# A change to a kernel

A Trainium2 kernel in raw Bass. Each change is traced through the code before it is run; then its result is given, and at the end why.

## The inputs

The reference program's inputs, by name, type and shape:

~~~text
x: float32 [32, 64, 256]
ctx_2048: float32 [32, 64, 256]
g_xattn: float32 [1]
g_ffn: float32 [1]
L0_xattn_gamma: float32 []
L0_ffn_router_weight: float32 [16, 256]
L0_ffn_router_bias: float32 [16]
L0_ffn_gate_up_proj: float32 [16, 256, 512]
L0_ffn_gate_up_proj_bias: float32 [16, 512]
L0_ffn_down_proj: float32 [16, 256, 256]
L0_ffn_down_proj_bias: float32 [16, 256]
~~~

## The kernel

This version passes the check below. Parts that the changes do not touch are left out, as marked.

~~~python
from contextlib import ExitStack
import concourse.bass as bass
from concourse import mybir
F32 = mybir.dt.float32
BF16 = mybir.dt.bfloat16
U32 = mybir.dt.uint32
I32 = mybir.dt.int32
ALU = mybir.AluOpType
ACT = mybir.ActivationFunctionType
AX = mybir.AxisListType
IndexOnAxis = bass.IndirectOffsetOnAxis
P = 128
EPS = 1e-5
ALPHA = 1.702
LIMIT = 7.0
HEADS = 8
TOPK = 4
MROW = 96
MB_PARTS = 3
def flamingo_gated_kernel(nc, x, ctx_in, g_xattn, g_ffn, gamma, router_w, router_b,
                          gate_up, gate_up_b, down, down_b, out):
    NB, CH, L = x.shape
    DH = CH // HEADS
    E, H, F2 = gate_up.shape
    D = F2 // 2
    TOK = NB * CH
    NT = TOK // P
    PAIRS = 2 * HEADS
    HC = H // P
    SCALE = float(DH) ** -0.5
    NPROD = 6
    STK = NPROD * DH
    REGION = P + TOK
    ROWS = E * REGION + P
    YSLOTS = 12
    PW = H + E
    MT = TOK * TOPK // P + E
    MWORDS = MT // 4 + 1
    SKIP = 2 * TOK * TOPK
    assert (P, L, MT % 4) == (2 * CH, H, 0)
    x_rows = x.rearrange("b c l -> (b c) l")
    ctx_rows = ctx_in.rearrange("b c l -> (b c) l")
    out_rows = out.rearrange("b c l -> (b c) l")
    stacks = nc.dram_tensor("stacks", [NT, 2 * NPROD, P, L], BF16, kind="Internal").ap()
    att_raw = nc.dram_tensor("att_raw", [NB * 2, P, L], F32, kind="Internal").ap()
    rden_dram = nc.dram_tensor("rden_dram", [NB * HEADS, L], F32, kind="Internal").ap()
    xd = nc.dram_tensor("xd", [ROWS, PW], F32, kind="Internal").ap()
    yd = nc.dram_tensor("yd", [TOPK * TOK, H], F32, kind="Internal").ap()
    with ExitStack() as stack:
        def sb(name, shape, dt):
            return stack.enter_context(nc.sbuf_tensor(name, shape, dt))
        def sem(name):
            return stack.enter_context(nc.semaphore(name))
        bank = [stack.enter_context(nc.psum_tensor(f"bank{i}", [P, 512], F32)) for i in range(8)]
        S1, ST = bank[0:2], bank[2:4]
        PV, MVB, HB, RB = bank[4:8]
        GU, XTB, ATB, YB = bank[0:2], bank[2], bank[3], bank[4:6]
        wgu = sb("wgu", [P, E, HC, F2], F32)
        wdn = sb("wdn", [P, E, HC, H], F32)
        xs = sb("xs", [P, NT, L], F32)
# ... lines 61 to 63 left out
        stk = area[:, 4096:12288].bitcast(BF16).rearrange("p (s two j l) -> p s two j l", s=4, two=2, j=HEADS)
# ... lines 65 to 68 left out
        vt = work[:, 4096:5120].rearrange("p (s c j v) -> p s c j v", s=2, c=2, j=PAIRS)
# ... lines 70 to 105 left out
        zpay = sb("zpay", [P, PW], F32)
        wr = sb("wr", [P, HC, E], F32)
# ... lines 108 to 118 left out
        seen = sb("seen", [P, 2, E], BF16)
# ... lines 120 to 123 left out
        gates = sb("gates", [P, 3], F32)
        minus_half = sb("minus_half", [P, 1], F32)
        ident = sb("ident", [P, P], F32)
        identb = sb("identb", [P, P], BF16)
        before = sb("before", [P, P], BF16)
        ones = sb("ones", [P, P], BF16)
        iota_i = work[:, 0:3 * TOPK * E].bitcast(I32).rearrange("p (n k e) -> p n k e", n=3, k=TOPK)
        iota_f = sb("iota_f", [P, 3, TOPK, E], F32)
        e_iota, k_base, e_region = iota_f[:, 0], iota_f[:, 1], iota_f[:, 2, 0]
        tok_i = sb("tok_i", [P, NT], I32)
        tok_f = sb("tok_f", [P, NT], F32)
# ... lines 135 to 137 left out
        cnt, tiles_of, ends, begins, base, started, done, held = (sb(n, [P, E], F32) for n in
            ("cnt", "tiles_of", "ends", "begins", "base", "started", "done", "held"))
# ... lines 140 to 145 left out
        tab_word = sb("tab_word", [1, MWORDS], I32)
        idxc = sb("idxc", [P, 4], U32)
        names = """passed x_in small_in w_in bias_in consts gates_ready wr_T wr_ready
            stats1 var1 var2 rstd1 q_ready k1_ready q1_ready kr_ready rem_ready k2_ready q2_ready split_ready stats1_link
            scores scores_T max_ready exp_ready pv_ready mpart_ready mpart_link m_T m_T_copied
            v_T v_T_copied o_copied rden_ready x1_ready x1_link stats2 stats2_link rstd2 h_ready h_T
            h_T_copied logits route_link route1 ranks route2 scattered counts table_link tile_rows_ready tile_rows_T table_ready stacks_set zpay_set late_link late_consts
            x_T x_T_copied gu_ready act_T act_T_copied y_ready y_copied biased gate_ready sig_ready act_link
            act_ready dest_ready wts_link wts_ready exp_w fin_ready rd_out zero_in x_in_late setup_link sum_link pow_link""".split()
        S = {n: sem(n) for n in names}
        parts_out = [sem(f"parts_out{i}") for i in range(2)]
        stk_in = [sem(f"stk_in{i}") for i in range(4)]
        mrow_in = [sem(f"mrow_in{i}") for i in range(4)]
        cs_in = [sem(f"cs_in{i}") for i in range(2)]
        cv_in = [sem(f"cv_in{i}") for i in range(2)]
# ... lines 161 to 165 left out
        y_out = [sem(f"y_out{i}") for i in range(4)]
        yk_in = [sem(f"yk_in{i}") for i in range(YSLOTS)]
        fin_out = sem("fin_out")
        class Step:
            def __init__(self, half, odd):
                self.half, self.odd, self.loop = half, odd, not isinstance(half, int)
            def on(self, lag):
                return self.loop or 0 <= 2 * self.half + self.odd - lag < NT
            def tile(self, lag):
                a, odd = divmod(self.odd - lag, 2)
                return 2 * self.half + 2 * a + odd, self.half + a, odd
            def least(self, v, small):
                return self.loop or v >= small
        LAST = NT + 5
        def steps(eng, body):
            for t in range(-2, 6):
                body(Step(t // 2, t % 2))
            with eng.Fori(3, 7) as half:
                body(Step(half, 0))
                body(Step(half, 1))
            for t in range(14, LAST):
                body(Step(t // 2, t % 2))
        def wait(eng, step, s, v):
            if step.least(v, 1):
                eng.wait_ge(s, v)
        def settle(eng):
            eng.sem_inc(S["passed"], 1)
        def chain(eng, s, per, u):
            count = [0]
            def link(ins):
                count[0] += 1
                assert count[0] <= per
                ins.then_inc(s, 1)
                eng.wait_ge(s, u * per + count[0])
            return link
        def chunk_loop(eng, body):
            for i in range(-1, 4):
                body(i // 4, i % 4)
            with eng.Fori(1, MT // 4 - 1) as quarter:
                for r in range(4):
                    body(quarter, r)
            for i in range(MT - 4, MT + 2):
                body(i // 4, i % 4)
        def etile(quarter, r, lag):
            a, slot = divmod(r - lag, 4)
            i = 4 * quarter + 4 * a + slot
            return i, quarter + a, slot, (not isinstance(i, int)) or 0 <= i < MT
        def tile_rows(rows, u):
            return rows[bass.ds(P * u, P)].rearrange("(a d) l -> d a l", d=DH)
        def experts_of(eng, quarter):
            held_word = eng.value_load(tab_word[0:1, bass.ds(quarter, 1)], min_val=0, max_val=2 ** 24 - 1)
            return lambda k: (held_word >> (4 * (k + 2))) & (E - 1)
        block = stack.enter_context(nc.Block())
        @block.sync
        def _(sp):
            for t in range(2):
                sp.dma_start(xs[:, t], tile_rows(x_rows, t)).then_inc(S["x_in"], 16)
            sp.dma_start(cs[:, 0], tile_rows(ctx_rows, 0)).then_inc(cs_in[0], 16)
            sp.dma_start(gates[:, 0:1], g_xattn.rearrange("(a b) -> a b", a=1).to_broadcast([P, 1])).then_inc(S["small_in"], 16)
            sp.dma_start(gates[:, 1:2], g_ffn.rearrange("(a b) -> a b", a=1).to_broadcast([P, 1])).then_inc(S["small_in"], 16)
            sp.dma_start(gates[:, 2:3], gamma.to_broadcast([P, 1])).then_inc(S["small_in"], 16)
            sp.dma_start(br[:], router_b.rearrange("(a e) -> a e", a=1).to_broadcast([P, E])).then_inc(S["small_in"], 16)
            sp.dma_start(wr_nat[:], router_w).then_inc(S["small_in"], 16)
            def stack_read(s, u, uh, r, b):
                sp.wait_ge(parts_out[r], 48 * (uh + 1))
                settle(sp)
                wait(sp, s, S["scores_T"], PAIRS * (u - 2) + HEADS * (b + 1))
                settle(sp)
                src = stacks[bass.ds(u, 1)].rearrange("o (two i) (d a) l -> (o i d) two a l", two=2, a=PAIRS)
                slot = 2 * r + b
                sp.dma_start(stk[0:STK, slot], src[:, :, HEADS * b:HEADS * (b + 1)]).then_inc(stk_in[slot], 16)
            def bias_load(to, rows, four):
                some = slice(4 * four, 4 * four + 4)
                sp.dma_start(to[:, some], rows[some].unsqueeze(0).to_broadcast([P, 4, rows.shape[1]])).then_inc(S["bias_in"], 16)
            def slot_bias(slot):
                sp.wait_ge(S["scores_T"], HEADS * (2 * NT - 3 + slot))
                bias_load(bias_gu, gate_up_b, slot)
            def body(s):
                t = None if s.loop else 2 * s.half + s.odd
                if s.on(3):
                    u, uh, r = s.tile(3)
                    sp.wait_ge(S["rden_ready"], u + 1)
                    settle(sp)
                    to = rden_dram[bass.ds(16 * u, 16)].rearrange("a (s i) -> (a s) i", s=8)
                    sp.dma_start(to, rden[:, r]).then_inc(S["rd_out"], 16)
                if s.on(0):
                    stack_read(s, *s.tile(0), 1)
                if s.on(-2) and (s.loop or t > -2):
                    u, uh, r = s.tile(-2)
                    wait(sp, s, S["rem_ready"], u - 1)
                    settle(sp)
                    sp.dma_start(cs[:, r], tile_rows(ctx_rows, u)).then_inc(cs_in[r], 16)
                if t == NT:
                    slot_bias(1)
                if s.on(-1):
                    u, uh, r = s.tile(-1)
# ... lines 262 to 272 left out
                if s.on(3):
                    u, uh, r = s.tile(3)
                    sp.wait_ge(S["rd_out"], 16 * (u + 1))
                    settle(sp)
                    wait(sp, s, S["x1_ready"], u)
# ... lines 278 to 280 left out
                if s.on(2):
                    u, uh, r = s.tile(2)
# ... lines 283 to 285 left out
                    wait(sp, s, S["rden_ready"], u - 1)
                    settle(sp)
                    sp.dma_start(den[:, r], src[DH].rearrange("a (s i) -> a s i", s=8)).then_inc(nat_in[r], 16)
                    wait(sp, s, S["x1_ready"], u - 1)
                    settle(sp)
                    sp.dma_start(nat[:, r], src[0:DH]).then_inc(nat_in[r], 16)
                if s.on(-1):
                    if t == -1:
                        sp.wait_ge(S["stacks_set"], 2)
                    stack_read(s, *s.tile(-1), 0)
                if t == NT:
                    bias_load(bias_dn, down_b, 0)
                if t == NT + 1:
                    slot_bias(3)
                if s.on(0):
                    expert = s.tile(0)[0]
                    if s.on(0) and (s.loop or expert > 0):
                        sp.wait_ge(S["m_T_copied"], 2 * expert + 1)
                        settle(sp)
                    sp.dma_start(wgu[:, expert], gate_up[expert].rearrange("(c p) f -> p c f", p=P)).then_inc(S["w_in"], 16)
                if s.on(0):
                    sp.dma_start(wdn[:, expert], down[expert].rearrange("(c p) f -> p c f", p=P)).then_inc(S["w_in"], 16)
                if t in range(4):
                    sp.wait_ge(S["zpay_set"], 1)
                    to = xd[4 * t * REGION:4 * (t + 1) * REGION].rearrange("(e r) f -> r e f", e=4)
                    sp.dma_start(to[0:P], zpay[:].unsqueeze(1).to_broadcast([P, 4, PW])).then_inc(S["zero_in"], 16)
                if t == 4:
                    sp.dma_start(xd[E * REGION:ROWS], zpay[:]).then_inc(S["zero_in"], 16)
                if t == NT - 2:
                    bias_load(bias_dn, down_b, 1)
                if t == NT - 1:
                    bias_load(bias_dn, down_b, 3)
                    slot_bias(0)
                if t == NT:
                    slot_bias(2)
            for t in range(2, NT):
                sp.dma_start(xs[:, t], tile_rows(x_rows, t)).then_inc(S["x_in_late"], 16)
            steps(sp, body)
            sp.wait_ge(S["tile_rows_ready"], 1)
            sp.wait_ge(S["zero_in"], 16 * (E // 4 + 1))
            for r in range(2):
                sp.wait_ge(sc_out[r], 16 * TOPK * NT // 2)
            def expert_loads(quarter, r):
                i, iq, slot, on = etile(quarter, r, -1)
                if on:
                    if not isinstance(iq, int) or iq >= 1:
                        sp.wait_ge(S["x_T"], i - 3)
                        sp.wait_ge(S["dest_ready"], i - 3)
                    row = sp.value_load(tab_row[0:1, bass.ds(i, 1)], min_val=0, max_val=ROWS - P)
                    sp.dma_start(xt[:, slot], xd[bass.ds(row, P)]).then_inc(xt_in[slot], 16)
            chunk_loop(sp, expert_loads)
            for r in range(4):
                sp.wait_ge(y_out[r], 16 * (MT // 4))
            yv = yd.rearrange("(k t p) f -> t p k f", k=TOPK, p=P)
            for u in range(YSLOTS):
                sp.dma_start(yk[:, u], yv[u]).then_inc(yk_in[u], 16)
            for u in range(NT):
                sp.wait_ge(S["fin_ready"], u + 1)
                if u + YSLOTS < NT:
                    sp.dma_start(yk[:, u], yv[u + YSLOTS]).then_inc(yk_in[u], 16)
                sp.dma_start(tile_rows(out_rows, u), xs[:, u]).then_inc(fin_out, 16)
            sp.wait_ge(fin_out, 16 * NT)
        @block.gpsimd
        def _(pool):
            link = chain(pool, S["setup_link"], 12, 0)
            link(nc.gpsimd.memset(zpay[:, 0:H], 0.0))
            nc.gpsimd.memset(zpay[:, H:PW].bitcast(U32), SKIP).then_inc(S["zpay_set"], 1)
            link(nc.gpsimd.memset(ident[:], 0.0))
            link(nc.gpsimd.affine_select(out=ident[:], in_=ident[:], compare_op=ALU.not_equal, fill=1.0, base=0,
                                         pattern=[[-1, P]], channel_multiplier=1))
            link(nc.gpsimd.tensor_copy(identb[:], ident[:]))
            link(nc.gpsimd.memset(ones[:], 1.0))
            link(nc.gpsimd.affine_select(out=before[:], in_=ones[:], compare_op=ALU.is_gt, fill=0.0, base=0,
                                         pattern=[[1, P]], channel_multiplier=-1))
            nc.gpsimd.memset(minus_half[:], -0.5)
            nc.gpsimd.memset(vt[:, :, :, :, DH:2 * DH], 1.0)
            nc.gpsimd.memset(seen[:], 0.0)
            nc.gpsimd.iota(iota_i[:, 0], pattern=[[0, TOPK], [1, E]], base=0, channel_multiplier=0)
            nc.gpsimd.iota(iota_i[:, 1], pattern=[[TOK, TOPK], [0, E]], base=0, channel_multiplier=0)
            nc.gpsimd.iota(iota_i[:, 2], pattern=[[0, TOPK], [REGION, E]], base=P, channel_multiplier=0)
            link(nc.gpsimd.iota(tok_i[:], pattern=[[P, NT]], base=0, channel_multiplier=1))
            nc.gpsimd.tensor_copy(iota_f[:], iota_i[:])
            link(nc.gpsimd.tensor_copy(tok_f[:], tok_i[:]))
            nc.gpsimd.tensor_copy(tok_f[:], tok_f[:]).then_inc(S["consts"], 1)
            def late_consts():
                nc.gpsimd.memset(stk[:, :, 0].bitcast(F32), 0.0).then_inc(S["stacks_set"], 1)
                nc.gpsimd.memset(etab[:], 0.0)
                nc.gpsimd.memset(upto[:], 1.0)
                nc.gpsimd.tensor_scalar(minus_row[:], tok_f[:, 0:1], float(-P), float(-P), ALU.mult, ALU.add)
                nc.gpsimd.tensor_copy(tile_no[:], tok_f[:, 0:1]).then_inc(S["late_link"], 1)
                pool.wait_ge(S["late_link"], 1)
                nc.gpsimd.affine_select(out=upto[:], in_=upto[:], compare_op=ALU.is_ge, fill=0.0, base=0,
                                        pattern=[[1, E], [-1, E]], channel_multiplier=0).then_inc(S["late_consts"], 1)
            def rstd(rs, u, r, got, done):
                pool.wait_ge(got, u + 1)
                settle(pool)
                nc.gpsimd.tensor_tensor(rs[:, r, 1:2], rs[:, r, 0:1], minus_half[:], ALU.pow).then_inc(done, 1)
            def max_parts(s, b):
                n = 2 * s.tile(0)[0] + b
                b = b % 2
                pool.wait_ge(S["max_ready"], HEADS * (n + 1))
                link = chain(pool, S["mpart_link"], 3, n)
                wait(pool, s, S["m_T"], n - 1)
                settle(pool)
                link(nc.gpsimd.tensor_copy(mpart[:, b, 0], mx[:, b]))
                link(nc.gpsimd.tensor_tensor(mrem[:, b], mx[:, b], mpart[:, b, 0], ALU.subtract))
                settle(pool)
                link(nc.gpsimd.tensor_copy(mpart[:, b, 1], mrem[:, b]))
                nc.gpsimd.tensor_tensor(mpart[:, b, 2], mrem[:, b], mpart[:, b, 1], ALU.subtract).then_inc(S["mpart_ready"], 1)
            def scatter_rows(s, choices):
                u, uh, r = s.tile(5)
                pool.wait_ge(S["route2"], u + 1)
                settle(pool)
                for k in choices:
                    nc.gpsimd.indirect_dma_start(out=xd, out_offset=IndexOnAxis(slots[:, r, k:k + 1], 0),
                                                 in_=pay[:, r], in_offset=None).then_inc(sc_out[r], 16)
            def body(s):
                if not s.loop and 2 * s.half + s.odd == -1:
                    late_consts()
                if s.on(1):
                    max_parts(s, -1)
                if s.on(4):
                    u, uh, r = s.tile(4)
                    rstd(rs2, u, r, S["var2"], S["rstd2"])
                if s.on(5):
                    scatter_rows(s, (0,))
                if s.on(-2):
                    u, uh, r = s.tile(-2)
                    pool.wait_ge(S["k1_ready"], u + 1)
                    nc.gpsimd.tensor_tensor(kr[:], cs[:, r], parts[:, r, K1], ALU.subtract).then_inc(S["kr_ready"], 1)
                    rstd(rs1, u, r, S["var1"], S["rstd1"])
                if s.on(0):
                    max_parts(s, 0)
                if s.on(3):
                    u, uh, r = s.tile(3)
                    pool.wait_ge(nat_in[r], 32 * (uh + 1))
                    pool.wait_ge(rdb_in, 16 * (u + 1))
                    link = chain(pool, S["x1_link"], 1, u)
                    link(nc.gpsimd.tensor_tensor(nat[:, r], nat[:, r], rdb[:], ALU.mult))
                    nc.gpsimd.tensor_tensor(xs[:, u], xs[:, u], nat[:, r], ALU.add).then_inc(S["x1_ready"], 1)
                if s.on(-2):
                    u, uh, r = s.tile(-2)
                    pool.wait_ge(S["q1_ready"], u + 1)
                    nc.gpsimd.tensor_tensor(qf[:], qf[:], parts[:, r, Q1], ALU.subtract).then_inc(S["rem_ready"], 1)
                if s.on(5):
                    scatter_rows(s, (1,))
                if s.on(-2):
                    u, uh, r = s.tile(-2)
                    pool.wait_ge(S["k2_ready"], u + 1)
                    nc.gpsimd.tensor_tensor(parts[:, r, K3], kr[:], parts[:, r, K2], ALU.subtract)
                    pool.wait_ge(S["q2_ready"], u + 1)
                    nc.gpsimd.tensor_tensor(parts[:, r, Q3], qf[:], parts[:, r, Q2], ALU.subtract).then_inc(S["split_ready"], 1)
                if s.on(5):
                    scatter_rows(s, (2, 3))
            steps(pool, body)
            def scatter(quarter, r):
                i, iq, slot, on = etile(quarter, r, 2)
                if on:
                    pool.wait_ge(S["y_copied"], i + 1)
                    settle(pool)
                    nc.gpsimd.indirect_dma_start(out=yd, out_offset=IndexOnAxis(idxc[:, slot:slot + 1], 0),
                                                 in_=ysb[:, slot], in_offset=None, bounds_check=TOPK * TOK - 1,
                                                 oob_is_err=False).then_inc(y_out[slot], 16)
            chunk_loop(pool, scatter)
        @block.scalar
        def _(act_e):
            act_e.wait_ge(S["small_in"], 80)
            nc.scalar.activation(gates[:, 0:2], gates[:, 0:2], ACT.Tanh).then_inc(S["gates_ready"], 1)
            act_e.wait_ge(S["wr_T"], 1)
            nc.scalar.copy(wr[:], HB[:, 0:HC * E].rearrange("p (c e) -> p c e", c=HC)).then_inc(S["wr_ready"], 1)
            def body(s):
                for b in range(2):
                    for j in range(HEADS):
                        if s.on(1):
                            u = s.tile(1)[0]
                            n = PAIRS * u + HEADS * b + j
                            act_e.wait_ge(S["scores_T"], n + 1)
                            wait(act_e, s, S["pv_ready"], 2 * (2 * u + b - 1) + j // 4 + 1)
                            nc.scalar.activation(prob[:, j], ST[j % 2][:], ACT.Exp, scale=SCALE).then_inc(S["exp_ready"], 1)
                        at = HEADS * b + j
                        if s.on(-2):
                            u, uh, r = s.tile(-2)
                            if at == 5:
                                act_e.wait_ge(cs_in[r], 16 * (uh + 1))
                                wait(act_e, s, parts_out[r], 48 * uh)
                                wait(act_e, s, S["split_ready"], u)
                                nc.scalar.copy(parts[:, r, K1], cs[:, r]).then_inc(S["k1_ready"], 1)
                            if at == 10:
                                act_e.wait_ge(S["q_ready"], u + 1)
                                nc.scalar.copy(parts[:, r, Q1], qf[:]).then_inc(S["q1_ready"], 1)
                            if at == 9:
                                act_e.wait_ge(S["kr_ready"], u + 1)
                                nc.scalar.copy(parts[:, r, K2], kr[:]).then_inc(S["k2_ready"], 1)
                            if at == 13:
                                act_e.wait_ge(S["rem_ready"], u + 1)
                                nc.scalar.copy(parts[:, r, Q2], qf[:]).then_inc(S["q2_ready"], 1)
                        if at == 8 and s.on(0):
                            t, th, r = s.tile(0)
                            act_e.wait_ge(S["v_T"], t + 1)
                            wait(act_e, s, S["pv_ready"], 4 * (t - 1))
                            nc.scalar.copy(vt[:, r, :, :, 0:DH],
                                           HB[:, 0:2 * P].rearrange("p (c j v) -> p c j v", c=2, j=PAIRS)).then_inc(S["v_T_copied"], 1)
                        if j == 3 and (s.on(0) if b else s.on(1)):
                            n = 2 * s.tile(0)[0] + b - 1
                            rm = (b - 1) % 2
                            slot = (2 * s.odd + b - 1) % 4
                            act_e.wait_ge(S["m_T"], n + 1)
                            wait(act_e, s, mrow_in[(slot - 2) % 4], 16 * ((s.half if 2 * s.odd + b - 1 >= 0 else s.half - 1) + (1 if slot >= 2 else 0)))
                            nc.scalar.copy(mT[:, rm], MVB[0:MB_PARTS * PAIRS, 0:P // 2].bitcast(BF16)).then_inc(S["m_T_copied"], 1)
                        if j == 3 and (s.on(1) if b else s.on(2)):
                            n = 2 * s.tile(0)[0] + b - 3
                            act_e.wait_ge(S["pv_ready"], 2 * (n + 1))
                            wait(act_e, s, o_out, 16 * n)
                            nc.scalar.copy(osb[:], PV[:]).then_inc(S["o_copied"], 1)
                        if j == 4:
                            if s.on(0) if b else s.on(1):
                                n = 2 * s.tile(0)[0] + b - 1
                                slot = (2 * s.odd + b - 1) % 4
                                act_e.wait_ge(S["m_T_copied"], n + 1)
                                act_e.dma_start(stk[MROW:MROW + MB_PARTS, slot, 0], mT[:, (b - 1) % 2]).then_inc(mrow_in[slot], 16)
                            if s.on(1) if b else s.on(2):
                                n = 2 * s.tile(0)[0] + b - 3
                                act_e.wait_ge(S["o_copied"], n + 1)
                                act_e.dma_start(att_raw[bass.ds(2 * n, 2)].rearrange("a p l -> p a l"),
                                                osb[:].rearrange("p (a l) -> p a l", a=2)).then_inc(o_out, 16)
                        if at == 7 and s.on(4):
                            u = s.tile(4)[0]
                            act_e.wait_ge(S["h_T"], u + 1)
                            wait(act_e, s, S["logits"], u)
                            nc.scalar.copy(hT[:], HB[:, 2 * P:4 * P].rearrange("p (c q) -> p c q", c=HC)).then_inc(S["h_T_copied"], 1)
            steps(act_e, body)
            act_e.wait_ge(S["wts_link"], 1)
            nc.scalar.activation(wts[:], wts[:], ACT.Exp).then_inc(S["exp_w"], 1)
            def expert_act(quarter, r):
                i, iq, slot, on = etile(quarter, r, -1)
                if on:
                    act_e.wait_ge(S["x_T"], i + 1)
                    if not isinstance(i, int) or i >= 2:
                        act_e.wait_ge(S["gu_ready"], i - 1)
                    nc.scalar.copy(xT[:, slot % 2], XTB[:, 0:H]).then_inc(S["x_T_copied"], 1)
                i, iq, slot, on = etile(quarter, r, 0)
                if on:
                    act_e.wait_ge(S["gate_ready"], i + 1)
                    if not isinstance(i, int) or i >= 2:
                        act_e.wait_ge(S["act_ready"], i - 1)
                    nc.scalar.activation(glu[:, slot % 2], gub[:, slot % 2, :, 0], ACT.Sigmoid, scale=ALPHA).then_inc(S["sig_ready"], 1)
                i, iq, slot, on = etile(quarter, r, 1)
                if on:
                    act_e.wait_ge(S["act_T"], i + 1)
                    if not isinstance(i, int) or i >= 2:
                        act_e.wait_ge(S["y_ready"], i - 1)
                    nc.scalar.copy(actT[:, slot % 2], ATB[:, 0:D]).then_inc(S["act_T_copied"], 1)
            chunk_loop(act_e, expert_act)
        @block.vector
        def _(dve):
            nc.vector.memset(PV[:], 0.0)
            nc.vector.memset(stk[:, :, 1].bitcast(U32), 0xBF80BF80).then_inc(S["stacks_set"], 1)
            dve.wait_ge(S["consts"], 1)
            dve.wait_ge(S["gates_ready"], 1)
            nc.vector.tensor_tensor(gates[:, 2:3], gates[:, 0:1], gates[:, 2:3], ALU.mult).then_inc(S["gates_ready"], 1)
            dve.wait_ge(S["gates_ready"], 2)
            def route(s, at):
                u, uh, r = s.tile(4)
                if s.on(4):
                    done = 10 * u
                    if at == 10:
                        dve.wait_ge(S["logits"], u + 1)
                        nc.vector.tensor_tensor(lg[:], RB[:, 0:E], br[:], ALU.add).then_inc(S["route_link"], 1)
                    if at == 11:
                        dve.wait_ge(S["route_link"], done + 1)
                        settle(dve)
                        nc.vector.max(best[:], lg[:]).then_inc(S["route_link"], 1)
                    if at == 12:
                        dve.wait_ge(S["route_link"], done + 2)
                        nc.vector.tensor_copy(top[:, bass.ds(u, 1)], best[:].unsqueeze(1))
                        nc.vector.max_index(tidx[:], best[:], lg[:]).then_inc(S["route_link"], 1)
                        dve.wait_ge(S["route_link"], done + 3)
                        nc.vector.tensor_copy(tidf[:], tidx[:, 0:TOPK]).then_inc(S["route_link"], 1)
                    if at == 13:
                        dve.wait_ge(S["route_link"], done + 4)
                        nc.vector.tensor_tensor(hot[:], e_iota, tidf[:].unsqueeze(2).to_broadcast([P, TOPK, E]),
                                                ALU.is_equal).then_inc(S["route_link"], 1)
                    if at == 14:
                        dve.wait_ge(S["route_link"], done + 5)
                        with nc.allow_low_precision("counts up to 16"):
                            nc.vector.tensor_reduce(pick[:, r], hot[:].rearrange("p k e -> p e k"), AX.X, ALU.add).then_inc(S["route_link"], 1)
                        nc.vector.tensor_tensor(tmp[:], hot[:], k_base, ALU.mult).then_inc(S["route_link"], 1)
                    if at == 15:
                        dve.wait_ge(S["route_link"], done + 7)
                        nc.vector.tensor_tensor(seen[:, 1 - r], seen[:, r], pick[:, r], ALU.add).then_inc(S["route1"], 1)
                        nc.vector.tensor_reduce(dst[:], tmp[:].rearrange("p k e -> p e k"), AX.X, ALU.add).then_inc(S["route_link"], 1)
                u, uh, r = s.tile(5)
                if s.on(5):
                    done = 10 * u + 8
                    if at == 0:
                        dve.wait_ge(S["route_link"], done)
                        settle(dve)
                        nc.vector.tensor_scalar(pay[:, r, H:PW].bitcast(U32), dst[:], tok_f[:, bass.ds(u, 1)], None, ALU.add)
                    if at == 2:
                        dve.wait_ge(S["ranks"], u + 1)
                        nc.vector.tensor_tensor(slot_base[:], RB[:, E:2 * E], e_region, ALU.add).then_inc(S["route_link"], 1)
                    if at == 3:
                        dve.wait_ge(S["route_link"], done + 1)
                        nc.vector.tensor_tensor(tmp[:], hot[:], slot_base[:].unsqueeze(1).to_broadcast([P, TOPK, E]),
                                                ALU.mult).then_inc(S["route_link"], 1)
                    if at == 4:
                        dve.wait_ge(S["route_link"], done + 2)
                        with nc.allow_low_precision("whole numbers under 2 ** 24"):
                            nc.vector.tensor_reduce(slots[:, r], tmp[:], AX.X, ALU.add).then_inc(S["route2"], 1)
            def body(s):
                for at in range(PAIRS):
                    b, j = divmod(at, HEADS)
                    if s.on(0):
                        t = s.tile(0)[0]
                        dve.wait_ge(S["scores"], PAIRS * t + at + 1)
                        if j == 0:
                            wait(dve, s, S["mpart_ready"], 2 * t + b - 1)
                        nc.vector.tensor_reduce(mx[:, b, 2 * j:2 * j + 2], S1[j % 2][:].rearrange("p (c l) -> p c l", c=2),
                                                AX.X, ALU.max).then_inc(S["max_ready"], 1)
                    if s.on(4) and at == 0:
                        u, uh, r = s.tile(4)
                        dve.wait_ge(S["x1_ready"], u + 1)
                        nc.vector.bn_stats(st2[:], xs[:, u]).then_inc(S["stats2_link"], 1)
                    if s.on(4) and at == 1:
                        u, uh, r = s.tile(4)
                        dve.wait_ge(S["stats2_link"], u + 1)
                        settle(dve)
                        nc.vector.bn_aggr(mv2[:, r], st2[:]).then_inc(S["stats2"], 1)
                    if s.on(-2) and at == 5:
                        u, uh, r = s.tile(-2)
                        dve.wait_ge(S["x_in"], 32)
                        if s.loop or u >= 2:
                            dve.wait_ge(S["x_in_late"], 16 * (NT - 2))
                        nc.vector.bn_stats(st1[:], xs[:, u]).then_inc(S["stats1_link"], 1)
                    if s.on(-2) and at == 6:
                        u, uh, r = s.tile(-2)
                        dve.wait_ge(S["stats1_link"], u + 1)
                        settle(dve)
                        nc.vector.bn_aggr(mv1[:, r], st1[:]).then_inc(S["stats1"], 1)
                    if s.on(4) and at == 2:
                        u, uh, r = s.tile(4)
                        dve.wait_ge(S["stats2"], u + 1)
                        nc.vector.tensor_scalar(rs2[:, r, 0:1], mv2[:, r, 1:2], EPS, None, ALU.add).then_inc(S["var2"], 1)
                    if s.on(-2) and at == 7:
                        u, uh, r = s.tile(-2)
                        dve.wait_ge(S["stats1"], u + 1)
                        nc.vector.tensor_scalar(rs1[:, r, 0:1], mv1[:, r, 1:2], EPS, None, ALU.add).then_inc(S["var1"], 1)
                    if s.on(4) and at == 4:
                        u, uh, r = s.tile(4)
                        dve.wait_ge(S["rstd2"], u + 1)
                        wait(dve, s, sc_out[r], 16 * TOPK * uh)
                        nc.vector.tensor_scalar(pay[:, r, 0:H], xs[:, u], mv2[:, r, 0:1], rs2[:, r, 1:2],
                                                ALU.subtract, ALU.mult).then_inc(S["h_ready"], 1)
                    if s.on(-2) and at == 9:
                        u, uh, r = s.tile(-2)
                        dve.wait_ge(S["rstd1"], u + 1)
                        wait(dve, s, S["split_ready"], u)
                        nc.vector.tensor_scalar(qf[:], xs[:, u], mv1[:, r, 0:1], rs1[:, r, 1:2],
                                                ALU.subtract, ALU.mult).then_inc(S["q_ready"], 1)
                    if s.on(2) and at == 13:
                        u, uh, r = s.tile(2)
                        dve.wait_ge(nat_in[r], 32 * (uh + 1))
                        wait(dve, s, S["rd_out"], 16 * (u - 1))
                        nc.vector.reciprocal(rden[:, r], den[:, r]).then_inc(S["pow_link"], 1)
                    if s.on(2) and at == 14:
                        u, uh, r = s.tile(2)
                        dve.wait_ge(S["pow_link"], u + 1)
                        nc.vector.tensor_scalar(rden[:, r], rden[:, r], gates[:, 2:3], None, ALU.mult).then_inc(S["rden_ready"], 1)
                    route(s, at)
# ... lines 655 to 675 left out
            nc.vector.tensor_scalar(ntab[:, 3:4], ntab[:, 0:1], float(E - 1), None, ALU.min).then_inc(S["tile_rows_T"], 1)
            dve.wait_ge(S["tile_rows_T"], 2)
            nc.vector.tensor_copy(tab_row[:], MVB[0:1, 0:MT]).then_inc(S["tile_rows_ready"], 1)
            link(nc.vector.tensor_copy(etab[:, 2:MT + 2], MVB[0:1, P:P + MT]))
            def tile_of_word(k):
                return etab[:, k:k + 4 * (MWORDS - 1) + 1:4]
# ... lines 682 to 684 left out
            nc.vector.scalar_tensor_tensor(tab_word[:], word[:], 16.0, tile_of_word(0), ALU.mult, ALU.add).then_inc(S["table_ready"], 1)
# ... lines 686 to 691 left out
            nc.vector.tensor_tensor(wts[:], wts[:], wsum[:].unsqueeze(2).to_broadcast([P, NT, TOPK]), ALU.mult).then_inc(S["wts_ready"], 1)
# ... lines 693 to 705 left out
                    nc.vector.tensor_copy(idxc[:, slot:slot + 1], xt[:, slot, bass.ds(e + H, 1)].bitcast(U32)).then_inc(S["dest_ready"], 1)
# ... lines 707 to 724 left out
                    nc.vector.scalar_tensor_tensor(act[:, slot % 2], up, 1.0, glu[:, slot % 2], ALU.add, ALU.mult).then_inc(S["act_ready"], 1)
# ... lines 726 to 737 left out
        def _(pe):
# ... lines 739 to 744 left out
            def value_product(s, n, lag, b, quad, c):
                u, uh, r = s.tile(lag)
# ... lines 747 to 758 left out
            def body(s):
                t = s.tile(0)[0]
                for at in range(PAIRS):
                    b, j = divmod(at, HEADS)
                    if s.on(1):
                        u, uh, r = s.tile(1)
# ... lines 765 to 774 left out
                    if s.on(0):
                        t, th, r = s.tile(0)
# ... lines 777 to 785 left out
                    if at == 0 and s.on(5):
                        u, uh, r = s.tile(5)
                        pe.wait_ge(S["route1"], u + 1)
                        nc.tensor.matmul(RB[:, E:2 * E], before[:], pick[:, r], start=True, stop=False)
                        nc.tensor.matmul(RB[:, E:2 * E], ones[:], seen[:, r], start=False, stop=True).then_inc(S["ranks"], 1)
                    if at == 4 and s.on(0):
                        t, th, r = s.tile(0)
# ... lines 793 to 805 left out
                    if at == 6 and s.on(4):
                        u, uh, r = s.tile(4)
# ... lines 808 to 812 left out
                    if at == 9 and s.on(4):
                        u = s.tile(4)[0]
# ... lines 815 to 827 left out
            nc.tensor.matmul(RB[:, 0:E], ones[:], seen[:, NT % 2], start=True, stop=True).then_inc(S["counts"], 1)
            pe.wait_ge(S["tile_rows_T"], 1)
            nc.tensor.transpose(MVB[0:1, 0:MT], ntab[0:MT, 2:3], ident[0:MT, 0:MT])
            nc.tensor.transpose(MVB[0:1, P:P + MT], ntab[0:MT, 3:4], ident[0:MT, 0:MT]).then_inc(S["tile_rows_T"], 1)
# ... lines 832 to 874 left out
_INS = ["x", "ctx_2048", "g_xattn", "g_ffn", "L0_xattn_gamma", "L0_ffn_router_weight", "L0_ffn_router_bias",
        "L0_ffn_gate_up_proj", "L0_ffn_gate_up_proj_bias", "L0_ffn_down_proj", "L0_ffn_down_proj_bias"]
def kernel(**inputs):
# ... lines 878 to 882 left out
    for name in _INS:
# ... lines 884 to 887 left out
        args.append(nc.dram_tensor(f"in_{name}", a.shape, mybir.dt.from_np(a.dtype), kind="ExternalInput").ap())
    out = nc.dram_tensor("out_x", inputs["x"].shape, F32, kind="ExternalOutput").ap()
# ... lines 890 to 893 left out
~~~

## The check

Each version is built for the chip and then run in the instruction-level simulator with its race detector on. The run must end, and the outputs must be finite and agree with the reference within bounds. A version can fail by a data race, a semaphore race, a deadlock, NaN or inf, wrong values, a read of memory that it has not written, or a refusal by the build. The simulator fills memory that was never written with NaN and refuses most reads of bytes that still belong to an earlier tile.

## Change 1, to the kernel above

~~~diff
--- before.py
+++ after.py
@@ -34,10 +34,10 @@
     ROWS = E * REGION + P
     YSLOTS = 12
     PW = H + E
-    MT = TOK * TOPK // P + E
-    MWORDS = MT // 4 + 1
+    MT = (TOK * TOPK - E) // P + E
+    MWORDS = (MT + 5) // 4
     SKIP = 2 * TOK * TOPK
-    assert (P, L, MT % 4) == (2 * CH, H, 0)
+    assert (P, L) == (2 * CH, H)
     x_rows = x.rearrange("b c l -> (b c) l")
     ctx_rows = ctx_in.rearrange("b c l -> (b c) l")
     out_rows = out.rearrange("b c l -> (b c) l")
@@ -151,7 +151,7 @@
             v_T v_T_copied o_copied rden_ready x1_ready x1_link stats2 stats2_link rstd2 h_ready h_T
             h_T_copied logits route_link route1 ranks route2 scattered counts table_link tile_rows_ready tile_rows_T table_ready stacks_set zpay_set late_link late_consts
             x_T x_T_copied gu_ready act_T act_T_copied y_ready y_copied biased gate_ready sig_ready act_link
-            act_ready dest_ready wts_link wts_ready exp_w fin_ready rd_out zero_in x_in_late setup_link sum_link pow_link""".split()
+            act_ready dest_ready wts_link wts_ready exp_w fin_ready rd_out zero_in x_in_next x_in_late setup_link sum_link pow_link""".split()
         S = {n: sem(n) for n in names}
         parts_out = [sem(f"parts_out{i}") for i in range(2)]
         stk_in = [sem(f"stk_in{i}") for i in range(4)]
@@ -201,10 +201,11 @@
         def chunk_loop(eng, body):
             for i in range(-1, 4):
                 body(i // 4, i % 4)
-            with eng.Fori(1, MT // 4 - 1) as quarter:
+            last = (MT - 1) // 4
+            with eng.Fori(1, last) as quarter:
                 for r in range(4):
                     body(quarter, r)
-            for i in range(MT - 4, MT + 2):
+            for i in range(4 * last, MT + 2):
                 body(i // 4, i % 4)
         def etile(quarter, r, lag):
             a, slot = divmod(r - lag, 4)
@@ -218,9 +219,11 @@
         block = stack.enter_context(nc.Block())
         @block.sync
         def _(sp):
-            for t in range(2):
-                sp.dma_start(xs[:, t], tile_rows(x_rows, t)).then_inc(S["x_in"], 16)
+            sp.dma_start(xs[:, 0], tile_rows(x_rows, 0)).then_inc(S["x_in"], 16)
             sp.dma_start(cs[:, 0], tile_rows(ctx_rows, 0)).then_inc(cs_in[0], 16)
+            sp.dma_start(xs[:, 1], tile_rows(x_rows, 1)).then_inc(S["x_in"], 16)
+            for t in (2, 3):
+                sp.dma_start(xs[:, t], tile_rows(x_rows, t)).then_inc(S["x_in_next"], 16)
             sp.dma_start(gates[:, 0:1], g_xattn.rearrange("(a b) -> a b", a=1).to_broadcast([P, 1])).then_inc(S["small_in"], 16)
             sp.dma_start(gates[:, 1:2], g_ffn.rearrange("(a b) -> a b", a=1).to_broadcast([P, 1])).then_inc(S["small_in"], 16)
             sp.dma_start(gates[:, 2:3], gamma.to_broadcast([P, 1])).then_inc(S["small_in"], 16)
@@ -250,6 +253,9 @@
                     sp.dma_start(to, rden[:, r]).then_inc(S["rd_out"], 16)
                 if s.on(0):
                     stack_read(s, *s.tile(0), 1)
+                if t == 0:
+                    for v in range(4, NT):
+                        sp.dma_start(xs[:, v], tile_rows(x_rows, v)).then_inc(S["x_in_late"], 16)
                 if s.on(-2) and (s.loop or t > -2):
                     u, uh, r = s.tile(-2)
                     wait(sp, s, S["rem_ready"], u - 1)
@@ -289,14 +295,14 @@
                     wait(sp, s, S["x1_ready"], u - 1)
                     settle(sp)
                     sp.dma_start(nat[:, r], src[0:DH]).then_inc(nat_in[r], 16)
+                if t == NT + 2:
+                    slot_bias(3)
                 if s.on(-1):
                     if t == -1:
                         sp.wait_ge(S["stacks_set"], 2)
                     stack_read(s, *s.tile(-1), 0)
                 if t == NT:
                     bias_load(bias_dn, down_b, 0)
-                if t == NT + 1:
-                    slot_bias(3)
                 if s.on(0):
                     expert = s.tile(0)[0]
                     if s.on(0) and (s.loop or expert > 0):
@@ -318,8 +324,6 @@
                     slot_bias(0)
                 if t == NT:
                     slot_bias(2)
-            for t in range(2, NT):
-                sp.dma_start(xs[:, t], tile_rows(x_rows, t)).then_inc(S["x_in_late"], 16)
             steps(sp, body)
             sp.wait_ge(S["tile_rows_ready"], 1)
             sp.wait_ge(S["zero_in"], 16 * (E // 4 + 1))
@@ -335,7 +339,7 @@
                     sp.dma_start(xt[:, slot], xd[bass.ds(row, P)]).then_inc(xt_in[slot], 16)
             chunk_loop(sp, expert_loads)
             for r in range(4):
-                sp.wait_ge(y_out[r], 16 * (MT // 4))
+                sp.wait_ge(y_out[r], 16 * ((MT + 3 - r) // 4))
             yv = yd.rearrange("(k t p) f -> t p k f", k=TOPK, p=P)
             for u in range(YSLOTS):
                 sp.dma_start(yk[:, u], yv[u]).then_inc(yk_in[u], 16)
@@ -347,28 +351,28 @@
             sp.wait_ge(fin_out, 16 * NT)
         @block.gpsimd
         def _(pool):
-            link = chain(pool, S["setup_link"], 12, 0)
-            link(nc.gpsimd.memset(zpay[:, 0:H], 0.0))
+            nc.gpsimd.memset(minus_half[:], -0.5)
+            nc.gpsimd.memset(stk[:, :, 0].bitcast(F32), 0.0).then_inc(S["stacks_set"], 1)
+            nc.gpsimd.memset(zpay[:, 0:H], 0.0)
             nc.gpsimd.memset(zpay[:, H:PW].bitcast(U32), SKIP).then_inc(S["zpay_set"], 1)
-            link(nc.gpsimd.memset(ident[:], 0.0))
-            link(nc.gpsimd.affine_select(out=ident[:], in_=ident[:], compare_op=ALU.not_equal, fill=1.0, base=0,
-                                         pattern=[[-1, P]], channel_multiplier=1))
-            link(nc.gpsimd.tensor_copy(identb[:], ident[:]))
-            link(nc.gpsimd.memset(ones[:], 1.0))
-            link(nc.gpsimd.affine_select(out=before[:], in_=ones[:], compare_op=ALU.is_gt, fill=0.0, base=0,
-                                         pattern=[[1, P]], channel_multiplier=-1))
-            nc.gpsimd.memset(minus_half[:], -0.5)
-            nc.gpsimd.memset(vt[:, :, :, :, DH:2 * DH], 1.0)
-            nc.gpsimd.memset(seen[:], 0.0)
-            nc.gpsimd.iota(iota_i[:, 0], pattern=[[0, TOPK], [1, E]], base=0, channel_multiplier=0)
-            nc.gpsimd.iota(iota_i[:, 1], pattern=[[TOK, TOPK], [0, E]], base=0, channel_multiplier=0)
-            nc.gpsimd.iota(iota_i[:, 2], pattern=[[0, TOPK], [REGION, E]], base=P, channel_multiplier=0)
-            link(nc.gpsimd.iota(tok_i[:], pattern=[[P, NT]], base=0, channel_multiplier=1))
-            nc.gpsimd.tensor_copy(iota_f[:], iota_i[:])
-            link(nc.gpsimd.tensor_copy(tok_f[:], tok_i[:]))
-            nc.gpsimd.tensor_copy(tok_f[:], tok_f[:]).then_inc(S["consts"], 1)
-            def late_consts():
-                nc.gpsimd.memset(stk[:, :, 0].bitcast(F32), 0.0).then_inc(S["stacks_set"], 1)
+            def constants():
+                link = chain(pool, S["setup_link"], 12, 0)
+                link(nc.gpsimd.memset(ident[:], 0.0))
+                link(nc.gpsimd.affine_select(out=ident[:], in_=ident[:], compare_op=ALU.not_equal, fill=1.0, base=0,
+                                             pattern=[[-1, P]], channel_multiplier=1))
+                link(nc.gpsimd.tensor_copy(identb[:], ident[:]))
+                link(nc.gpsimd.memset(ones[:], 1.0))
+                link(nc.gpsimd.affine_select(out=before[:], in_=ones[:], compare_op=ALU.is_gt, fill=0.0, base=0,
+                                             pattern=[[1, P]], channel_multiplier=-1))
+                nc.gpsimd.memset(vt[:, :, :, :, DH:2 * DH], 1.0)
+                nc.gpsimd.memset(seen[:], 0.0)
+                nc.gpsimd.iota(iota_i[:, 0], pattern=[[0, TOPK], [1, E]], base=0, channel_multiplier=0)
+                nc.gpsimd.iota(iota_i[:, 1], pattern=[[TOK, TOPK], [0, E]], base=0, channel_multiplier=0)
+                nc.gpsimd.iota(iota_i[:, 2], pattern=[[0, TOPK], [REGION, E]], base=P, channel_multiplier=0)
+                link(nc.gpsimd.iota(tok_i[:], pattern=[[P, NT]], base=0, channel_multiplier=1))
+                nc.gpsimd.tensor_copy(iota_f[:], iota_i[:])
+                link(nc.gpsimd.tensor_copy(tok_f[:], tok_i[:]))
+                nc.gpsimd.tensor_copy(tok_f[:], tok_f[:]).then_inc(S["consts"], 1)
                 nc.gpsimd.memset(etab[:], 0.0)
                 nc.gpsimd.memset(upto[:], 1.0)
                 nc.gpsimd.tensor_scalar(minus_row[:], tok_f[:, 0:1], float(-P), float(-P), ALU.mult, ALU.add)
@@ -400,15 +404,17 @@
                     nc.gpsimd.indirect_dma_start(out=xd, out_offset=IndexOnAxis(slots[:, r, k:k + 1], 0),
                                                  in_=pay[:, r], in_offset=None).then_inc(sc_out[r], 16)
             def body(s):
-                if not s.loop and 2 * s.half + s.odd == -1:
-                    late_consts()
+                t = None if s.loop else 2 * s.half + s.odd
+                tail = not s.loop and t > NT
+                if t == -1:
+                    constants()
                 if s.on(1):
                     max_parts(s, -1)
                 if s.on(4):
                     u, uh, r = s.tile(4)
                     rstd(rs2, u, r, S["var2"], S["rstd2"])
                 if s.on(5):
-                    scatter_rows(s, (0,))
+                    scatter_rows(s, range(TOPK) if tail else (0,))
                 if s.on(-2):
                     u, uh, r = s.tile(-2)
                     pool.wait_ge(S["k1_ready"], u + 1)
@@ -427,7 +433,7 @@
                     u, uh, r = s.tile(-2)
                     pool.wait_ge(S["q1_ready"], u + 1)
                     nc.gpsimd.tensor_tensor(qf[:], qf[:], parts[:, r, Q1], ALU.subtract).then_inc(S["rem_ready"], 1)
-                if s.on(5):
+                if s.on(5) and not tail:
                     scatter_rows(s, (1,))
                 if s.on(-2):
                     u, uh, r = s.tile(-2)
@@ -435,7 +441,7 @@
                     nc.gpsimd.tensor_tensor(parts[:, r, K3], kr[:], parts[:, r, K2], ALU.subtract)
                     pool.wait_ge(S["q2_ready"], u + 1)
                     nc.gpsimd.tensor_tensor(parts[:, r, Q3], qf[:], parts[:, r, Q2], ALU.subtract).then_inc(S["split_ready"], 1)
-                if s.on(5):
+                if s.on(5) and not tail:
                     scatter_rows(s, (2, 3))
             steps(pool, body)
             def scatter(quarter, r):
@@ -449,11 +455,13 @@
             chunk_loop(pool, scatter)
         @block.scalar
         def _(act_e):
-            act_e.wait_ge(S["small_in"], 80)
-            nc.scalar.activation(gates[:, 0:2], gates[:, 0:2], ACT.Tanh).then_inc(S["gates_ready"], 1)
-            act_e.wait_ge(S["wr_T"], 1)
-            nc.scalar.copy(wr[:], HB[:, 0:HC * E].rearrange("p (c e) -> p c e", c=HC)).then_inc(S["wr_ready"], 1)
             def body(s):
+                if not s.loop and 2 * s.half + s.odd == -1:
+                    act_e.wait_ge(S["small_in"], 80)
+                    nc.scalar.activation(gates[:, 0:2], gates[:, 0:2], ACT.Tanh).then_inc(S["gates_ready"], 1)
+                if not s.loop and 2 * s.half + s.odd == 0:
+                    act_e.wait_ge(S["wr_T"], 1)
+                    nc.scalar.copy(wr[:], HB[:, 0:HC * E].rearrange("p (c e) -> p c e", c=HC)).then_inc(S["wr_ready"], 1)
                 for b in range(2):
                     for j in range(HEADS):
                         if s.on(1):
@@ -539,11 +547,6 @@
         @block.vector
         def _(dve):
             nc.vector.memset(PV[:], 0.0)
-            nc.vector.memset(stk[:, :, 1].bitcast(U32), 0xBF80BF80).then_inc(S["stacks_set"], 1)
-            dve.wait_ge(S["consts"], 1)
-            dve.wait_ge(S["gates_ready"], 1)
-            nc.vector.tensor_tensor(gates[:, 2:3], gates[:, 0:1], gates[:, 2:3], ALU.mult).then_inc(S["gates_ready"], 1)
-            dve.wait_ge(S["gates_ready"], 2)
             def route(s, at):
                 u, uh, r = s.tile(4)
                 if s.on(4):
@@ -593,6 +596,13 @@
                         with nc.allow_low_precision("whole numbers under 2 ** 24"):
                             nc.vector.tensor_reduce(slots[:, r], tmp[:], AX.X, ALU.add).then_inc(S["route2"], 1)
             def body(s):
+                if not s.loop and 2 * s.half + s.odd == -1:
+                    nc.vector.memset(stk[:, :, 1].bitcast(U32), 0xBF80BF80).then_inc(S["stacks_set"], 1)
+                if not s.loop and 2 * s.half + s.odd == 1:
+                    dve.wait_ge(S["consts"], 1)
+                    dve.wait_ge(S["gates_ready"], 1)
+                    nc.vector.tensor_tensor(gates[:, 2:3], gates[:, 0:1], gates[:, 2:3], ALU.mult).then_inc(S["gates_ready"], 1)
+                    dve.wait_ge(S["gates_ready"], 2)
                 for at in range(PAIRS):
                     b, j = divmod(at, HEADS)
                     if s.on(0):
@@ -613,9 +623,12 @@
                         nc.vector.bn_aggr(mv2[:, r], st2[:]).then_inc(S["stats2"], 1)
                     if s.on(-2) and at == 5:
                         u, uh, r = s.tile(-2)
-                        dve.wait_ge(S["x_in"], 32)
-                        if s.loop or u >= 2:
-                            dve.wait_ge(S["x_in_late"], 16 * (NT - 2))
+                        if s.loop or u >= 4:
+                            dve.wait_ge(S["x_in_late"], 16 * (NT - 4))
+                        elif u >= 2:
+                            dve.wait_ge(S["x_in_next"], 32)
+                        else:
+                            dve.wait_ge(S["x_in"], 32)
                         nc.vector.bn_stats(st1[:], xs[:, u]).then_inc(S["stats1_link"], 1)
                     if s.on(-2) and at == 6:
                         u, uh, r = s.tile(-2)
~~~

### Trace

1. The hunks, in order.
- `MT = (TOK * TOPK - E) // P + E`, `MWORDS = (MT + 5) // 4`, and the assert loses `MT % 4`.
- New semaphore `x_in_next`.
- `chunk_loop` bounds use `last`.
- SP: tiles 0 and 1 of `xs` are counted on `x_in`, 2 and 3 on `x_in_next`, the rest on `x_in_late` at t == 0. `slot_bias(3)` moves to t == NT + 2. The `y_out` totals change.
- Pool: the preamble keeps only `minus_half`, the `stk` half and `zpay`. The other constants move into `constants()` at t == -1. In the tail all four scatters go together.
- ACT: Tanh moves to t == -1, and the `wr` copy to t == 0.
- DVE: the `stk[:, :, 1]` memset moves to t == -1, and the `consts`/`gates_ready` block to t == 1. The `x_in` waits are split.

2. Is MT large enough? The printed code points to E = 16 and NT = 16: one expert is loaded per tile, and four `zpay` writes cover four experts each. So TOK·TOPK = 8192, old MT = 80, and new MT = 8176 // 128 + 16 = 63 + 16 = 79. The worst routing needs at most floor((8192 + 16·127) / 128) = floor(79.875) = 79 tiles. The bound is exact. MWORDS = 84 // 4 = 21, and the old value was 80 // 4 + 1 = 21, so the table words stay the same. The shape of `etab` is not printed.

3. Loop bounds: `last` = 78 // 4 = 19. The first trips are i = -1..3, the Fori quarters 1..18 give 4..75, and the tail is 76..80. At i = 80 with lag 2, the tile is 78, the last one. At i = 78 with lag -1, the tile is 79, which is off. In the loop, the largest tile at lag -1 is 76, a valid one. Word index 20 is below 21. The `y_out` totals are 82//4 = 20, 81//4 = 20, 80//4 = 20 and 79//4 = 19, whose sum is 79. Each slot matches its scatters.

4. x loads: u = 0, 1 wait for `x_in` 32 from two DMAs. u = 2, 3 wait for `x_in_next` 32 from two. u >= 4 wait for 16·12 = 192 from `range(4, 16)`. Each wait asks for the full total, so a partial completion cannot satisfy it, which agrees with the Trainium skill's DMA page. The Fori steps start at t = 6, u = 8, so the late wait is the right one. Can SP fail to reach t == 0 while DVE waits at t == 2? The read before it needs `parts_out` for tile 0, which comes from step -2 work. No cycle appears.

5. `slot_bias(3)` waits for `scores_T` 8·(32 - 3 + 3) = 256 = 16·16, the last score. It is now issued later on SP, so its guard is as strong as before. In the scatter tail, t = 17..20 issues four DMAs per tile after `route2`. The per-parity total stays 16·4·8 = 512, and `pay` reuse still waits for `sc_out[r]`.

6. Does the startup deadlock? Pool at t = -2 needs `k1_ready`, `var1`, `q1_ready`, `k2_ready` and `q2_ready`, all fed by ACT and DVE at t = -2 without `consts`. ACT at t = -1 needs `small_in` 80, which is five DMAs. ACT at t = 0 needs `wr_T`, whose PE lines are left out. `consts` comes at Pool t = -1, before any Pool wait of that step except its own links. DVE at t = 1 meets `gates_ready` 1, increments, then meets 2. The first printed DVE use of the product is `rden` at t = 2. No printed cycle exists. Whether PE orders its first `HB` value transpose after `wr_ready` is in left-out lines.

7. `stacks_set` still reaches 2 from one Pool and one DVE increment, and SP waits for the full 2. `iota_i` lies in `work[:, 0:192]`. What else lies there is left out, so no overlap can be claimed.

8. Who orders `minus_half`? Pool now begins with `nc.gpsimd.memset(minus_half[:], -0.5)`, which has no increment. Then come the `stk` memset (increments `stacks_set`) and two `zpay` memsets (the second increments `zpay_set`). Pool waits for neither. The first reader is `nc.gpsimd.tensor_tensor(rs[:, r, 1:2], rs[:, r, 0:1], minus_half[:], ALU.pow)` at t = -2. The waits before it are `k1_ready` (ACT, after `cs_in`) and `var1` (DVE, after `stats1` and `x_in`). Does either pass through Pool? ACT at that point has waited only for `cs_in`. DVE has run a `PV` memset and statistics, and its `consts` wait is now at t = 1. No chain carries the completion of the memset back to Pool. The version before had `link(nc.gpsimd.iota(tok_i...))` after this memset, and that wait covered it. The pair is now a same-engine write and read with no semaphore between.

9. Same question for `tok_f`. In `constants()`, `tensor_copy(tok_f[:], tok_f[:]).then_inc(S["consts"], 1)` is followed by two memsets and then `tensor_scalar(minus_row[:], tok_f[:, 0:1], ...)` and `tensor_copy(tile_no[:], tok_f[:, 0:1])`. Pool does not wait for `consts`. The last link covers only the earlier copy from `tok_i`. Formerly a whole step -2 lay between, and DVE had waited for `consts` before producing `var1`, so Pool learned of completion through it. That path is gone too.

10. Does a same-engine pair count? On silicon these reads stay in the writer's partitions. The Trainium skill's GPSIMD page describes each core taking its own share in order, and names stale reads only across cores, so the value would likely be right. The check, however, is a race detector. The kernel places an explicit wait on every comparable printed pair: `x1_link` between two Pool operations on `nat`, `mpart_link` through `mrem`, and `late_link` between `memset(upto[:])` and its `affine_select` although other Pool instructions stand between them. That pattern suggests such pairs must be ordered by a semaphore, and that intervening instructions do not serve. It is evidence, not proof.

11. Weighing: the tile arithmetic, the load split and the tail scatters close. Two Pool reads lost the waits that covered them. `minus_half` is met first, at t = -2, on every schedule, with `tok_f` after it at t = -1. The `HB` order cannot be judged from the printed lines. The forecast is a data race report on `minus_half`, with doubt left over how strictly the detector treats one engine's own order.

Verdict before the run: it fails with a data race (chance of passing: 35 in 100).

### Result

The version failed with a data race.

~~~text
RaceCondition: Single-core race (core 0)
READ(minus_half) without proper synchronization with prior op WRITE(minus_half) which is Pool instruction #5, but this READ is only synchronized with Pool instructions through #4.
Prior Instruction I-930 :  PL Memset out=[dt.float32@minus_half_set:[[1, 128], [1, 1]]] mode=Const constant=3204448256 
Current Instruction I-938 :  PL TensorTensor out=[dt.float32@rs1_set+1:[[4, 128], [1, 1]]] in=[dt.float32@rs1_set:[[4, 128], [1, 1]], dt.float32@minus_half_set:[[1, 128], [1, 1]]] op=AluOpType.pow  update:S[rstd1]++1
~~~

## Trying a fix

Step 8 found it: Pool instruction #5 is the `minus_half` memset (I-930), the `pow` read in `rstd` is I-938, and Pool's waits cover only #4. Pool must wait for `zpay_set`, which a later Pool memset increments. Step 9's `tok_f` pair needs a wait for `consts`.

~~~diff
--- before.py
+++ after.py
@@ -356,4 +356,5 @@
             nc.gpsimd.memset(zpay[:, 0:H], 0.0)
             nc.gpsimd.memset(zpay[:, H:PW].bitcast(U32), SKIP).then_inc(S["zpay_set"], 1)
+            pool.wait_ge(S["zpay_set"], 1)
             def constants():
                 link = chain(pool, S["setup_link"], 12, 0)
@@ -374,4 +375,5 @@
                 link(nc.gpsimd.tensor_copy(tok_f[:], tok_i[:]))
                 nc.gpsimd.tensor_copy(tok_f[:], tok_f[:]).then_inc(S["consts"], 1)
+                pool.wait_ge(S["consts"], 1)
                 nc.gpsimd.memset(etab[:], 0.0)
                 nc.gpsimd.memset(upto[:], 1.0)
~~~

Each wait follows the Pool instruction that makes its only increment, so neither can deadlock. The first covers `minus_half`, as the old link after it did; the second covers both `tok_f` reads. The moved constants may still hide a fault: `iota_i` and `vt` share `work` with left-out views, and the `HB` order against the later `wr` copy rests on left-out PE lines. A pass is more likely than not. Chance of passing: 72 in 100.

The patched version passed the check.

The pass confirms that the two waits together clear the check; the patched version was not run on a chip. The patch cures the reported pair with a semaphore wait and keeps the change. Pool now also waits for the `stk` and both `zpay` memsets before step -2. The `consts` hunk was not tested alone. The forecast guessed at left-out views of `work` and left-out PE lines for `HB`.

## Why change 1 failed

The deciding rule is the check's own, as its message shows: a read on one engine needs a wait or an explicit drain that covers the write, and program order does not supply it. Before the change, the wait inside `link(nc.gpsimd.iota(tok_i[:]` covered the earlier memset. The Trainium skill's GPSIMD page puts the stale-read hazard between different cores. Here the write and the read cover the same partitions from the same start, so each core reads only its own share, and likely only the checker objects.

The trace in hindsight. The forecast was right, and step 8 decided it. Steps 2, 3 and 5 hold on a recount: 79 tiles, 21 words, `y_out` totals of 20, 20, 20 and 19, then 256 and 512. Step 1's "keeps" is loose, since the `stk[:, :, 0]` memset was moved into the preamble from `late_consts()`. Step 2 inferred E and NT, and steps 6 and 7 stopped at left-out lines. Step 10 guessed the checker's rule from the kernel's own waits; the message settles that doubt. Step 11 counts two Pool reads that lost their cover; with both reads of `tok_f` there are three, on two tensors. Step 9's `tok_f` pair was never reported, because the run stopped at the earlier pair and the patched version orders both, so no run shows it to be a fault by itself. The pass also clears the `HB` and `work` doubts for the check.

To carry over. When setup instructions are moved or unlinked, list every earlier write on that engine that a removed or moved wait also covered, and find a wait or an explicit drain that covers each before every later access of its bytes; here this check asked for one even on the same engine, Pool.
